# A change to a kernel

A Trainium2 kernel in Tile for eight cores. Each change is traced through the code before it is run; then its result is given, and at the end why.

## The inputs

From the reference program:

~~~python
kernel_name = 'mk_seq_postln_d1_jaxref_r8_cdbf9e'
_drawn_inputs = setup_float32
def setup_float32(seed: int=0):
    np.random.seed(seed)
    _w = jnp.asarray
    def _L0_attn_setup():
        import jax, jax.numpy as jnp
        import numpy as np
        N_HEADS = 16
        HEAD_DIM = 64
        DIM = 128
        BATCH = 2
        SEQ = 256
        key = jax.random.key(0)
        ks = jax.random.split(key, 6)
        hd = N_HEADS * HEAD_DIM
        scale_in = 1.0 / np.sqrt(DIM)
        scale_out = 1.0 / np.sqrt(hd)
        return {'x': jax.random.normal(ks[0], (BATCH, SEQ, DIM), dtype=jnp.float32), 'Wq': jax.random.normal(ks[1], (DIM, hd), dtype=jnp.float32) * scale_in, 'Wk': jax.random.normal(ks[2], (DIM, hd), dtype=jnp.float32) * scale_in, 'Wv': jax.random.normal(ks[3], (DIM, hd), dtype=jnp.float32) * scale_in, 'Wo': jax.random.normal(ks[4], (hd, DIM), dtype=jnp.float32) * scale_out, 'bo': jnp.zeros((DIM,), dtype=jnp.float32)}
    _L0_attn_in = _L0_attn_setup()
    def _L0_ffn_setup():
        import jax, jax.numpy as jnp
        import numpy as np
        TOP_K = 2
        key = jax.random.key(0)
        k1, k2, k3, k4 = jax.random.split(key, 4)
        B, S, H, F, E = (2, 256, 128, 352, 8)
        hidden_states = jax.random.normal(k1, (B, S, H), dtype=jnp.float32)
        wqkv = jax.random.normal(k2, (3 * E, H), dtype=jnp.float32) * 0.02
        w1 = jax.random.normal(k3, (E, 2 * F, H), dtype=jnp.float32) * 0.02
        w2 = jax.random.normal(k4, (E, H, F), dtype=jnp.float32) * 0.02
        return {'hidden_states': hidden_states, 'wqkv': wqkv, 'w1': w1, 'w2': w2}
    _L0_ffn_in = _L0_ffn_setup()
    _d = {'L0_attn_x': _L0_attn_in['x'], 'L0_attn_Wq': _L0_attn_in['Wq'], 'L0_attn_Wk': _L0_attn_in['Wk'], 'L0_attn_Wv': _L0_attn_in['Wv'], 'L0_attn_Wo': _L0_attn_in['Wo'], 'L0_attn_bo': _L0_attn_in['bo'], 'L0_ffn_wqkv': _L0_ffn_in['wqkv'], 'L0_ffn_w1': _L0_ffn_in['w1'], 'L0_ffn_w2': _L0_ffn_in['w2']}
    _x0 = _d['L0_attn_x']
    _d['L0_attn_x'] = jax.random.normal(jax.random.fold_in(jax.random.key(0), 1), (2, 1024, 128), dtype=_x0.dtype)
    del _x0
    return _d
def setup_float32(seed=0):
    import zlib
    import numpy as np
    out = dict(_drawn_inputs(seed))
    spreads = {'L0_attn_bo': (0.0, 0.1)}
    factors = {'L0_ffn_wqkv': 8.0, 'L0_ffn_w1': 8.0, 'L0_ffn_w2': 8.0}
    for name, (base, spread) in spreads.items():
        noise = np.random.default_rng([zlib.crc32(name.encode()), seed]).standard_normal(out[name].shape)
        drawn = base * np.exp(spread * noise) if base else spread * noise
        out[name] = jnp.asarray(drawn.astype(out[name].dtype))
    for name, factor in factors.items():
        out[name] = (out[name] * factor).astype(out[name].dtype)
    return out
def setup_inputs():
    return {k: jnp.asarray(v).astype(jnp.bfloat16) for k, v in setup_float32(0).items()}
~~~

## The kernel

This version passes the check below. Parts that the changes do not touch are left out, as marked.

~~~python
from concourse import bass, mybir
from concourse.kernels.custom_comms.mesh import tile_mesh_allgather_device, tile_mesh_alltoall_device
from concourse.libnrt import PhysicalAddress, get_dma_mask_from_physical, logical_to_physical_core_id
F32, F16, BF16 = mybir.dt.float32, mybir.dt.float16, mybir.dt.bfloat16
ACT = mybir.ActivationFunctionType
ALU = mybir.AluOpType
AX = mybir.AxisListType.X
ENG = mybir.EngineType
def input_shard_spec():
    heads = ("core_b", "hbm")
    return {
        "L0_attn_x": ("core_a", None, None),
        "L0_attn_Wq": (None, heads),
        "L0_attn_Wk": (None, heads),
        "L0_attn_Wv": (None, heads),
        "L0_attn_Wo": (heads, None),
    }
def kernel(tc, ins, outs):
    nc = tc.nc
    x, Wq, Wk, Wv, Wo = (ins["L0_attn_" + n] for n in ("x", "Wq", "Wk", "Wv", "Wo"))
    bo, wqkv, w1, w2 = ins["L0_attn_bo"], ins["L0_ffn_wqkv"], ins["L0_ffn_w1"], ins["L0_ffn_w2"]
    out = outs[0]
# ... lines 23 to 26 left out
    ):
        warm = cp.tile([1, 1], F32, name="warm")
        nc.vector.memset(warm[:], 0.0)
        junk = cp.tile([128, 512], BF16, name="junk")
        nc.vector.memset(junk[:], 0.0)
        xT = cp.tile([128, 1024], BF16, name="xT")
        wq_s = cp.tile([128, 256], BF16, name="wq_s")
        wk_s = cp.tile([128, 256], BF16, name="wk_s")
        wv_s = cp.tile([128, 256], BF16, name="wv_s")
# ... lines 36 to 40 left out
        wo_s = cp.tile([128, 2, 128], BF16, name="wo_s")
        nc.sync.dma_start(out=wo_s[:], in_=Wo[:, :].rearrange("(c p) d -> p c d", p=128))
        bo_s = cp.tile([1, 128], BF16, name="bo_s")
        nc.sync.dma_start(out=bo_s[:], in_=bo[:].unsqueeze(0))
        wr_s = cp.tile([24, 128], BF16, name="wr_s")
        nc.sync.dma_start(out=wr_s[:], in_=wqkv[:, :])
        w1T = cp.tile([128, 1, 5632], BF16, name="w1T")
# ... lines 48 to 50 left out
        w2T = cp.tile([128, 3, 1024], BF16, name="w2T")
# ... lines 52 to 55 left out
        idf = cp.tile([128, 128], F32, name="idf")
        nc.gpsimd.memset(idf[:], 0.0)
        V = cp.tile([128, 8, 4, 65], F16, name="V")
# ... lines 59 to 62 left out
        for i in range(2):
            t = cp.tile([128, 128], BF16, name=f"xm{i}")
            src = x[0, i * 512:(i + 1) * 512, :].rearrange("(p t) d -> t p d", t=4)
            nc.gpsimd.dma_start(out=t[:], in_=src[bass.ds(j, 1), :, :].rearrange("t p d -> (t p) d"))
            xm.append(t[:])
        nc.gpsimd.affine_select(out=idf[:], in_=idf[:], compare_op=ALU.not_equal, fill=1.0, base=0, pattern=[[-1, 128]], channel_multiplier=1)
        idb = cp.tile([128, 128], BF16, name="idb")
        nc.gpsimd.tensor_copy(idb[:], idf[:])
        idh = cp.tile([128, 128], F16, name="idh")
        nc.gpsimd.tensor_copy(idh[:], idf[:])
        ones = cp.tile([1, 128], BF16, name="ones")
        nc.gpsimd.memset(ones[:], 1.0)
        nhalf = cp.tile([128, 1], F32, name="nhalf")
        nc.gpsimd.memset(nhalf[:], -0.5)
        iota = cp.tile([128, 8], F32, name="iota")
        nc.gpsimd.iota(iota[:], pattern=[[1, 8]], base=0, channel_multiplier=0, allow_small_or_imprecise_dtypes=True)
        kT = [cp.tile([128, 1024], F16, name=f"kT{h}") for h in range(2)]
        qT = [cp.tile([128, 1024], F16, name=f"qT{h}") for h in range(2)]
        wrT = cp.tile([128, 24], F32, name="wrT")
        ncs = cp.tile([128, 24], F32, name="ncs")
        mones = cp.tile([128, 128], F32, name="mones")
        nc.gpsimd.memset(mones[:], -1.0)
        send1 = [wp.tile([128, PZ[i] // 128, 128], F16, name=f"send1_{i}") for i in range(NP)]
        recv1 = [wp.tile([128, 4, 128], F16, name=f"recv1_{i}") for i in range(2)]
        send2 = [wp.tile([128, 128], BF16, name=f"send2_{i}") for i in range(2)]
        recv2 = [wp.tile([128, 8, 128], BF16, name=f"recv2_{i}") for i in range(2)]
        rall = wp.tile([128, 32], F32, name="rall")
        for t in recv2:
            nc.gpsimd.memset(t[:], 0.0)
        bads = wp.tile([1, 8, 1], F32, name="bads")
        badi = wp.tile([1, 1], mybir.dt.int32, name="badi")
        shared = [t[:] for t in (*recv1, *recv2, bads)]
        with tc.collective(replica_groups=[list(range(8))], shared_outs=shared, sems=NP + 3) as cc:
            with tc.manual_schedule(engines={ENG.PE, ENG.Activation, ENG.DVE}):
                body(tc, nc, cc, locals())
        v = nc.values_load(badi[0:1, 0:1], min_val=0, max_val=1)
        with tc.If(v > 0, preferred_fallthrough_block=False):
            exact(tc, nc, locals())
PZ = (512, 256, 256)
NP = len(PZ)
Q0 = tuple(sum(PZ[:i]) for i in range(NP))
GRP = (0, 1, 1)
PIECES = ((0,), (1, 2))
TOK = (slice(0, 128), slice(0, 64), slice(64, 128))
FO = (0, 128, 224)
RC = tuple(q // 32 for q in Q0)
POOL_SMALL = 0.12
POOL_MULTS = ((3, 6, 9), (1, 3, 5, 7))
FIN_ACT, LN1_ACT = (0,), ()
LAT = {"PE": 0.2, "ACT": 0.2, "DVE": 0.14, "POOL": 0.12, "SP": 0.0, "DMA": 0.0}
BANKS = {"s": ("s0", "s1"), "b": ("b0", "b1", "b2", "b3")}
WINDOW = {"PE": 0.25, "ACT": 0.3, "DVE": 0.05}
class Tl:
    def __init__(self, ring, shape, dtype=F32):
        self.ring, self.shape, self.dtype, self.ops, self.t = ring, shape, dtype, [], None
class Plan:
    def __init__(self):
        self.ops, self.prod, self.filler = [], {}, None
    def op(self, eng, dur, prio, fn, r=(), w=(), alloc=(), use=(), lat=None):
        deps = [d for k in r for d in self.prod[k]]
        i = len(self.ops)
        tiles = (*alloc, *use)
        for t in tiles:
            t.ops.append(i)
        for t in use:
            deps.append(t.ops[0])
        self.ops.append(dict(eng=eng, dur=dur, prio=prio, fn=fn, deps=sorted(set(deps) - {i}), alloc=alloc, lat=LAT[eng] if lat is None else lat))
        for k in w:
            self.prod.setdefault(k, []).append(i)
        return i
    def fill(self, t, t1, held, keep, end, order):
        count = int((t1 - t - 0.15) / 0.15)
        if count < 1 or t < self.fill_from(end):
            return
        for k in BANKS["b"]:
            us = held[k].ops if k in held else ()
            if k not in keep and all(u in end and end[u] + self.ops[u]["lat"] <= t for u in us):
                h = Tl("b", [128, 512])
                h.bank, held[k] = k, h
                i = len(self.ops)
                self.ops.append(dict(eng="PE", dur=0.14 * count, prio=99, fn=lambda: self.filler(h, count), deps=[], alloc=(), lat=LAT["PE"]))
                end[i] = t + 0.14 * count
                order.append((t, i))
                return
    def fill_from(self, end):
        return max([end.get(i, 1e9) for i in self.prod["last_s"]])
    def ready_at(self, key, t):
        self.op("DMA", 0.0, -100, lambda: None, w=[key], lat=t)
    def run(self):
        n = len(self.ops)
        end, order, done = {}, [], set()
        free, held, pick = {}, {}, {}
        todo = set(range(n))
        while todo:
            best, cands = None, []
            for i in todo:
                o = self.ops[i]
                if any(d not in end for d in o["deps"]):
                    continue
                t = max([free.get(o["eng"], 0.0)] + [end[d] + self.ops[d]["lat"] for d in o["deps"]])
                ok, taken = True, []
                for a in o["alloc"]:
                    best_bank = None
                    for k in BANKS[a.ring]:
                        if k in taken:
                            continue
                        us = held[k].ops if k in held else ()
                        if all(u in end for u in us):
                            f = max([0.0] + [end[u] + self.ops[u]["lat"] for u in us])
                            if best_bank is None or f < best_bank[0]:
                                best_bank = (f, k)
                    if best_bank is None:
                        ok = False
                        break
                    taken.append(best_bank[1])
                    t = max(t, best_bank[0])
                if not ok:
                    continue
                pick[i] = taken
                key = (t, o["prio"], i)
                cands.append(key)
                if best is None or key < best[0]:
                    best = (key, i)
            assert best is not None, [self.ops[i] for i in sorted(todo)][:5]
            t0, i = best[0][0], best[1]
            o = self.ops[i]
            for t, p, q in cands:
                if self.ops[q]["eng"] == o["eng"] and t <= t0 + WINDOW.get(o["eng"], 0.0) and (p, q) < (self.ops[i]["prio"], i):
                    i = q
            t0, o = next(t for t, p, q in cands if q == i), self.ops[i]
            if o["eng"] == "PE" and self.filler:
                self.fill(free.get("PE", 0.0), t0, held, pick.get(i, ()), end, order)
            end[i] = t0 + o["dur"]
            free[o["eng"]] = 0.0 if o["eng"] == "DMA" else end[i]
            for a, k in zip(o["alloc"], pick[i]):
                a.bank, held[k] = k, a
            todo.discard(i)
            order.append((t0, i))
        self.end = end
        return order
def sends(arm, parts, sem):
    base = arm.logical - arm.logical % 8
    src = arm.pa.phys
    taken, res = 0, []
    for rank, s, d, n in parts:
        dst = logical_to_physical_core_id(base + rank, arm.node_id_4, trn_type="TRN2")
        pa = PhysicalAddress.from_phys(dst)
        free = get_dma_mask_from_physical(src, dst) & ~taken
        mine = [e for e in range(16) if free >> e & 1][:n]
        assert len(mine) == n, (src, dst, free)
        mask = sum(1 << e for e in mine)
        taken |= mask
        res.append(bass.RemoteDMATransfer(
            dma_engine_mask=mask, srcs=[s], dsts=[bass.Dst(d, rid=pa.rid, pnc=pa.pnc, write_sem=sem.sem)]))
    return res
BAD_ABOVE = -4095.5
def exact(tc, nc, L):
    g = lambda *ns: [L[n] for n in ns]
    wp, ps, x, out, pid = g("wp", "ps", "x", "out", "pid")
    xT, wq_s, wk_s, wv_s, w1T, w2T, wo_s, bo_s, wrT = g("xT", "wq_s", "wk_s", "wv_s", "w1T", "w2T", "wo_s", "bo_s", "wrT")
    idf, idb, iota, ones, nhalf = g("idf", "idb", "iota", "ones", "nhalf")
    mm, DV, AC, PO = nc.tensor.matmul, nc.vector, nc.scalar, nc.gpsimd
    made = {}
    def sb(name, shape, dtype=F32):
        if name not in made:
            made[name] = wp.tile(list(shape), dtype, name="ex_" + name)
        return made[name]
    bank = [0]
    def psum(shape):
        bank[0] += 1
        return ps.tile(list(shape), F32, name=f"b{bank[0] % 4}")
# ... lines 234 to 238 left out
    for w, d in ((wq_s, q), (wk_s, k)):
        for hp in range(2):
            for c in range(2):
                t = psum([128, 512])
                mm(t[:], lhsT=w[:, hp * 128:(hp + 1) * 128], rhs=xT[:, c * 512:(c + 1) * 512], start=True, stop=True)
                DV.tensor_copy(d[:, hp, c * 512:(c + 1) * 512], t[:])
    for kt in range(8):
        t = psum([128, 256])
        mm(t[:], lhsT=xT[:, kt * 128:(kt + 1) * 128], rhs=wv_s[:], start=True, stop=True)
        DV.tensor_copy(v[:, kt, :], t[:])
    part, allp = sb("part", [128, 8, 256]), sb("allp", [128, 8, 256])
    a, aT, p, pT, nm, rsum, rinv = (sb(n, s) for n, s in (("a", [128, 256]), ("aT", [128, 2, 128]), ("p", [128, 1024]), ("pT", [128, 512]), ("nm", [128, 1]), ("rsum", [128, 1]), ("rinv", [128, 1])))
    pf = part[:].rearrange("p r f -> p (r f)")
    qc = sb("qc", [128, 2, 128])
    with tc.For_i(0, 1024, 128) as q0:
        DV.tensor_copy(qc[:], q[:, :, bass.ds(q0, 128)])
        for h in range(4):
            hp, lo = h // 2, h % 2 * 64
            s = ps.tile([128, 2, 512], F32, name=f"s{h % 2}")
# ... lines 258 to 263 left out
            o = ps.tile([128, 64], F32, name="b0")
            for c in range(2):
                t = ps.tile([128, 512], F32, name=f"b{1 + c}")
# ... lines 267 to 288 left out
    def layernorm(src, dst):
        DV.bn_stats(out=st[:], in_=src)
        DV.bn_aggr(out=mv[:], in_=st[:])
        DV.tensor_scalar(rs[:], mv[:, 1:2], 1e-5, None, op0=ALU.add)
        PO.tensor_tensor(rs[:], rs[:], nhalf[:], op=ALU.pow)
        DV.tensor_scalar(dst, src, mv[:, 0:1], rs[:, 0:1], op0=ALU.subtract, op1=ALU.mult)
    xf, mf = xw[:].rearrange("p u d -> p (u d)"), mine[:]
    with tc.For_i(0, 256, 128) as u0:
# ... lines 297 to 334 left out
        for ex in range(8):
            r, th, hb = psum([128, 128]), sb("th", [128, 384]), sb("hb", [128, 384], BF16)
            hg = ps.tile([128, 2, 512], F32, name=f"s{ex % 2}")
# ... lines 338 to 350 left out
def body(tc, nc, cc, L):
    g = lambda *ns: [L[n] for n in ns]
    cp, wp, ps = g("cp", "wp", "ps")
    warm, junk, xT, wq_s, wk_s, wv_s, w1T, w2T, wo_s, bo_s, wr_s, xm = g("warm", "junk", "xT", "wq_s", "wk_s", "wv_s", "w1T", "w2T", "wo_s", "bo_s", "wr_s", "xm")
    idf, idb, idh, ones, nhalf, iota, V, kT, qT, wrT, ncs, mones = g("idf", "idb", "idh", "ones", "nhalf", "iota", "V", "kT", "qT", "wrT", "ncs", "mones")
    send1, recv1, send2, recv2, rall, out = g("send1", "recv1", "send2", "recv2", "rall", "out")
    mm = nc.tensor.matmul
    DV, AC, PO = nc.vector, nc.scalar, nc.gpsimd
    P = Plan()
    cnt = [0]
    def sb(shape, dtype=F32, name="t"):
        cnt[0] += 1
        return wp.tile(list(shape), dtype, name=f"{name}_{cnt[0]}")
    def get(h):
        if h.t is None:
            h.t = ps.tile(list(h.shape), h.dtype, name=h.bank)
        return h.t
    def op(eng, dur, prio, fn, alloc=(), **kw):
        def go():
            for a in alloc:
                get(a)
            fn()
        return P.op(eng, dur, prio, go, alloc=alloc, **kw)
    dve = lambda n: (64 + n) / 960
    act = lambda n: 0.055 + n / 1200
    cost = {"DVE": dve, "ACT": act}
    def copy(eng):
        return AC.copy if eng == "ACT" else DV.tensor_copy
    for k, t in (("junk", 0.45), ("xT0", 2.7), ("xT1", 4.2), ("wk", 2.85), ("wq", 2.85), ("wv", 3.4), ("wo", 5.0), ("wr", 6.0), ("bo", 6.0), ("w1", 11.0), ("w2", 14.0), ("id", 5.0), ("xm", 8.0)):
        P.ready_at(k, t)
    def proj(w, wn, dst, dn, hp, lo, hi, eng, prio):
        h = Tl("b", [128, hi - lo])
        xs = [f"xT{c}" for c in range(lo // 512, (hi + 511) // 512)]
        def m():
            mm(h.t[:], lhsT=w[:, hp * 128:(hp + 1) * 128], rhs=xT[:, lo:hi], start=True, stop=True)
        def ev():
            o = dst[hp][:, lo:hi]
            if dn == "q":
                p = (512 if lo == 0 else 256) // 4
                o = o.rearrange("c (i t p) -> c i t p", t=4, p=p)
                copy(eng)(o, h.t[:].rearrange("c (i p t) -> c i t p", t=4, p=p))
            else:
                copy(eng)(o, h.t[:])
        op("PE", (hi - lo) / 1700 + 0.03, prio, m, alloc=(h,), r=[wn] + xs)
        ws = [f"{dn}{hp}_{c}" for c in range(lo // 128, hi // 128)]
        op(eng, cost[eng](hi - lo), prio, ev, use=(h,), w=ws)
    def first_q():
        o = qT[0][:, 0:512].rearrange("c (t p) -> c t p", t=4)
        for u, eng in ((0, "DVE"), (1, "ACT")):
            h = Tl("b", [128, 256])
            op("PE", 0.22, -10 + 0.1 * u, lambda u=u, h=h: mm(h.t[:], lhsT=wq_s[:, 0:128], rhs=xT[:, u * 256:u * 256 + 256], start=True, stop=True),
               alloc=(h,), r=["wq", "xT0"])
            op(eng, cost[eng](256), -10 + 0.1 * u, lambda u=u, h=h, eng=eng: copy(eng)(o[:, :, u * 64:u * 64 + 64], h.t[:].rearrange("c (p t) -> c t p", t=4)),
               use=(h,), w=[f"q0_{c}" for c in range(4)])
    def heat(prio, count, n=512):
        h = Tl("b", [128, 512])
        def go():
            for _ in range(count):
                mm(h.t[:, 0:n], lhsT=junk[:, 0:128], rhs=junk[:, 0:n], start=True, stop=True)
        op("PE", 0.43 * count * n / 512, prio, go, alloc=(h,), r=["junk"])
    heat(-20, 5)
    def filler(h, count):
        t = get(h)
        for _ in range(count):
            mm(t[:, 0:256], lhsT=junk[:, 0:128], rhs=junk[:, 0:256], start=True, stop=True)
    P.filler = filler
    def vproj(tp, prio):
        h = Tl("b", [128, 512])
        def m():
            for u in range(2):
                mm(h.t[:, u * 256:(u + 1) * 256], lhsT=xT[:, (2 * tp + u) * 128:(2 * tp + u + 1) * 128], rhs=wv_s[:], start=True, stop=True)
        op("PE", 0.3, prio, m, alloc=(h,), r=["wv", f"xT{tp // 2}"])
        op("DVE", dve(512), prio, lambda: DV.tensor_copy(V[:, 2 * tp:2 * tp + 2, :, 0:64], h.t[:].rearrange("p (t h d) -> p t h d", t=2, h=4)),
           use=(h,), w=[f"V{2 * tp}", f"V{2 * tp + 1}"])
# ... lines 425 to 432 left out
    proj(wk_s, "wk", kT, "k", 1, 0, 512, "DVE", 4.2)
    proj(wq_s, "wq", qT, "q", 1, 0, 512, "DVE", 4.4)
    proj(wk_s, "wk", kT, "k", 1, 512, 1024, "DVE", 8)
    proj(wq_s, "wq", qT, "q", 0, 512, 1024, "DVE", 11)
    proj(wq_s, "wq", qT, "q", 1, 512, 1024, "DVE", 14)
    def prep():
        h = Tl("b", [128, 24], BF16)
        op("PE", 0.07, 12, lambda: nc.tensor.transpose(h.t[:], wr_s[:], idb[0:24, 0:24]), alloc=(h,), r=["wr", "id"])
        op("DVE", dve(24), 12, lambda: DV.tensor_copy(wrT[:], h.t[:]), use=(h,), w=["wrT"])
        c = Tl("b", [128, 24])
        op("PE", 0.25, 13, lambda: mm(c.t[:], lhsT=mones[:], rhs=wrT[:], start=True, stop=True), alloc=(c,), r=["wrT", "id"])
        op("DVE", dve(24), 13, lambda: DV.tensor_copy(ncs[:], c.t[:]), use=(c,), w=["ncs"])
        op("POOL", 0.95, 13, lambda: PO.memset(w2T[0:32, 2, :], 0.0), r=["w2"], w=["w2z"])
    prep()
    units = [(i, hp, k) for i in range(NP) for hp in range(2) for k in range(8 * PZ[i] // 512)]
    asb, aT, av = {}, {}, {}
    def unit(n):
        i, hp, k = u = units[n]
        nk, nq = 512 // PZ[i], PZ[i] // 128
        s = Tl("s", [128, 2, 512])
        kts = [k * nk + c for c in range(nk)]
        p = wp.tile([128, 2, 512], F16, name=f"p_{n % 8}")
        def s_mm():
            for c, kt in enumerate(kts):
                for h in range(2):
                    mm(s.t[:, h, c * PZ[i]:(c + 1) * PZ[i]], lhsT=kT[hp][h * 64:(h + 1) * 64, kt * 128:(kt + 1) * 128],
                       rhs=qT[hp][h * 64:(h + 1) * 64, Q0[i]:Q0[i] + PZ[i]], start=True, stop=True)
        op("PE", 0.37, n - 2, s_mm, alloc=(s,), w=["last_s"] if n == len(units) - 1 else [], r=[f"k{hp}_{kt}" for kt in kts] + [f"q{hp}_{c}" for c in range(Q0[i] // 128, (Q0[i] + PZ[i]) // 128)])
        op("ACT", 0.905, n, lambda: AC.activation(p[:], s.t[:], ACT.Exp, scale=0.125), use=(s,), w=[("p", n)])
        if k == 0:
            av[i, hp] = [Tl("b", [128, 4, 65]) for _ in range(2)] if PZ[i] == 512 else [Tl("b", [128, 2, 2, 65])]
        ts = av[i, hp]
        def av_mm():
            for h in range(2):
                t = get(ts[h])[:] if PZ[i] == 512 else get(ts[0])[:, h]
                for c, kt in enumerate(kts):
                    for qs in range(nq):
                        first = kt == 0 and qs == 0 and (PZ[i] == 512 or h == 0)
                        mm(t[:, qs, :], lhsT=p[:, h, c * PZ[i] + qs * 128:c * PZ[i] + (qs + 1) * 128], rhs=V[:, kt, 2 * hp + h, :],
                           start=first, stop=(kt == 7), skip_group_check=True)
        kw = dict(alloc=tuple(ts)) if k == 0 else dict(use=tuple(ts))
        op("PE", 0.29, n + 0.5, av_mm, r=[("p", n)] + [f"V{kt}" for kt in kts], w=[("av", i, hp)], **kw)
    def norm(i, hp, prio):
        nq = PZ[i] // 128
        if hp == 0:
            asb[i] = sb([128, 2, nq, 2, 64], F16, "asb")
        a = asb[i]
        ts = av[i, hp]
        if PZ[i] == 512:
            for h in range(2):
                c = RC[i] + (hp * 2 + h) * 4
                r = rall[:, c:c + 4]
                op("DVE", 0.09, prio, lambda h=h, r=r: DV.reciprocal(r, ts[h].t[:, :, 64]), use=(ts[h],), r=[("av", i, hp)], w=[("rc", i, hp, h), "rall"])
                op("DVE", dve(256), prio, lambda h=h, r=r: DV.tensor_tensor(a[:, hp, :, h, :], ts[h].t[:, :, 0:64], r.unsqueeze(2).to_broadcast([128, 4, 64]), op=ALU.mult),
                   use=(ts[h],), r=[("rc", i, hp, h)], w=[("a", i, hp)])
        else:
            c = RC[i] + hp * 4
            r = rall[:, c:c + 4].rearrange("p (h q) -> p h q", h=2)
            op("DVE", 0.09, prio, lambda: DV.reciprocal(r, ts[0].t[:, :, :, 64]), use=(ts[0],), r=[("av", i, hp)], w=[("rc", i, hp), "rall"])
            op("DVE", dve(256), prio, lambda: DV.tensor_tensor(a[:, hp].rearrange("p q h d -> p h q d"), ts[0].t[:, :, :, 0:64], r.unsqueeze(3).to_broadcast([128, 2, 2, 64]), op=ALU.mult),
               use=(ts[0],), r=[("rc", i, hp)], w=[("a", i, hp)])
    def transp(i, hp, prio, eng="DVE"):
        nq = PZ[i] // 128
        h = Tl("b", [128, nq, 128], F16)
        aT[i, hp] = sb([128, nq, 128], F16, "aT")
        def tr():
            for qs in range(nq):
                nc.tensor.transpose(h.t[:, qs, :], asb[i][:, hp, qs, :, :].rearrange("p h d -> p (h d)"), idh[:])
        op("PE", 0.068 * nq, prio, tr, alloc=(h,), r=[("a", i, hp), "id"])
        op(eng, cost[eng](128 * nq), prio, lambda: copy(eng)(aT[i, hp][:], h.t[:]), use=(h,), w=[("aT", i, hp)])
    def wo_send(i, prio, eng="DVE"):
        nq = PZ[i] // 128
        h = Tl("b", [128, nq, 128])
        def wo():
            for qs in range(nq):
                for hp in range(2):
                    mm(h.t[:, qs, :], lhsT=aT[i, hp][:, qs, :], rhs=wo_s[:, hp, :], start=(hp == 0), stop=(hp == 1))
        def snd():
            for arm in tc.SwitchCoreId([ENG.Pool], n=256):
                r = arm.logical % 8
                jj, b4 = r % 4, r - r % 4
                if PZ[i] == 512:
                    src = [send1[i][:, k, :] for k in range(4)]
                else:
                    src = [send1[i][(k % 2) * 64:(k % 2) * 64 + 64, k // 2, :] for k in range(4)]
                cc.remote_dma_fused(sends(arm, [(b4 + k, src[k], recv1[GRP[i]][TOK[i], jj, :], 4) for k in range(4)], cc.sems[i]))
        op("PE", 0.068 * 2 * nq, prio, wo, alloc=(h,), r=[("aT", i, 0), ("aT", i, 1), "wo"])
        op(eng, cost[eng](128 * nq), prio, lambda: copy(eng)(send1[i][:], h.t[:]), use=(h,), w=[("s1", i)])
        op("POOL", 0.4, prio, snd, r=[("s1", i)], w=[("snd", i)], lat=1.2)
        op("DMA", 0.05, prio + 0.3, lambda: cc.wait_inc(cc.sems[i], 16, acquire=[recv1[GRP[i]][TOK[i]]]), r=[("snd", i)], w=[("rcv", i)])
    lnt = {}
    def layernorm(src, dst, tag, n, prio, r, use, w, on_act=False):
        st, mv, ve, rs = lnt[tag] = [sb([n, c], name="ln") for c in (6, 2, 1, 1)]
        op("DVE", dve(128), prio, lambda: DV.bn_stats(out=st[:], in_=src()), r=r, use=use, w=[(tag, 0)])
        op("DVE", 0.08, prio, lambda: DV.bn_aggr(out=mv[:], in_=st[:]), r=[(tag, 0)], w=[(tag, 1)])
        op("DVE", 0.07, prio, lambda: DV.tensor_scalar(ve[:], mv[:, 1:2], 1e-5, None, op0=ALU.add), r=[(tag, 1)], w=[(tag, 2)])
        op("POOL", 0.53, prio, lambda: PO.tensor_tensor(rs[:], ve[:], nhalf[0:n, :], op=ALU.pow), r=[(tag, 2)], w=[(tag, 3)])
        if on_act:
            nm, nb = sb([n, 1], name="ln"), sb([n, 1], name="ln")
            op("POOL", POOL_SMALL, prio, lambda: PO.tensor_scalar(nm[:], mv[:, 0:1], -1.0, None, op0=ALU.mult), r=[(tag, 1)], w=[(tag, 4)])
            op("POOL", POOL_SMALL, prio, lambda: PO.tensor_tensor(nb[:], nm[:], rs[:], op=ALU.mult), r=[(tag, 3), (tag, 4)], w=[(tag, 5)])
# ... lines 534 to 537 left out
    zts = {}
    def ln1(i, prio, raw=False):
        n = 128
        z = Tl("b", [n, 128])
        def z0():
            mm(z.t[:], lhsT=ones[:, 0:n], rhs=bo_s[:], start=True, stop=False)
            mm(z.t[:], lhsT=idb[:], rhs=xm[i], start=False, stop=False)
        def z1():
            for k in range(4):
                mm(z.t[:], lhsT=idh[:], rhs=recv1[i][:, k, :], start=False, stop=(k == 3))
# ... lines 548 to 553 left out
            op("PE", 0.12, prio, lambda: nc.tensor.transpose(h2.t[:], zs[:], idf[0:n, 0:n]), alloc=(h2,), r=[("zs", i), "id"])
# ... lines 555 to 559 left out
        op("PE", 0.12, prio, lambda: nc.tensor.transpose(h.t[:], x1[i][:], idf[0:n, 0:n]), alloc=(h,), r=[("x1", i), "id"])
# ... lines 561 to 563 left out
    def router(i, prio, use_exp):
        n = 128
        h = Tl("b", [n, 24])
        T = lambda s=(n, 8, 8), d=F32: sb(s, d, "r")
        B3 = [n, 8, 8]
        K = lambda k: ("r", i, k)
# ... lines 570 to 573 left out
        def dv(n_, fn, r, w, pr=prio):
            op("DVE", dve(n_), pr, fn, r=[K(x) for x in r], w=[K(w)])
# ... lines 576 to 607 left out
        def po(fn, r, w):
            op("POOL", POOL_SMALL, prio, fn, r=[K(x) for x in r], w=[K(w)])
# ... lines 610 to 616 left out
    hsb = {}
    def ffn_slot(i, chunks, ring, silu, prio, after=(), on_pool=()):
        n, half = 128, 2
        groups = [chunks[q:q + half] for q in range(0, len(chunks), half)]
        h = Tl(ring, [128, len(groups), 2, 256])
        for gi, cs in enumerate(groups):
            slot_part(i, h, gi, cs, silu, prio + 0.02 * gi, after, (cs[0][0] * 3 + cs[0][1]) // 2 in on_pool)
    def slot_part(i, h, gi, cs, silu, prio, after, on_pool):
        n = 128
        N = n * len(cs)
        A = lambda w: h.t[:, gi, w, 0:N]
        th, hb = sb([128, N], name="th"), sb([128, N], BF16, "h")
        def hm():
            for w in range(2):
                for q, (e, c) in enumerate(cs):
                    o = e * 704 + w * 352 + FO[c]
                    mm(A(w)[:, q * n:(q + 1) * n], lhsT=w1T[:, 0, o:o + 128], rhs=x1Tb[i][:], start=True, stop=True)
# ... lines 634 to 637 left out
        if on_pool:
            tb, gb = sb([128, N], BF16, "tb"), sb([128, N], BF16, "gb")
            op("ACT", act(N), prio, lambda: AC.activation(tb[:], A(0), ACT.Silu), use=(h,), r=["tab", (tag, "pe")], w=[tag])
            op("ACT", act(N), prio, lambda: AC.copy(gb[:], A(1)), use=(h,), r=[(tag, "pe")], w=[tag])
            op("POOL", 0.1 + 0.0022 * N, prio, lambda: PO.tensor_tensor(hb[:], tb[:], gb[:], op=ALU.mult), r=[tag], w=ws)
        elif silu:
            op("ACT", act(N), prio, lambda: AC.activation(th[:], A(0), ACT.Silu), use=(h,), r=["tab", (tag, "pe")], w=[tag])
            op("DVE", dve(N), prio, lambda: DV.tensor_tensor(hb[:], th[:], A(1), op=ALU.mult), use=(h,), r=[tag], w=ws)
        else:
            u = sb([128, N], name="u")
            op("ACT", act(N), prio, lambda: AC.activation(th[:], A(0), ACT.Tanh, scale=0.5), use=(h,), r=[(tag, "pe")], w=[tag])
            op("DVE", dve(N), prio, lambda: DV.scalar_tensor_tensor(u[:], th[:], 1.0, A(0), op0=ALU.add, op1=ALU.mult), use=(h,), r=[tag], w=[(tag, "u")])
            op("DVE", dve(N), prio, lambda: DV.scalar_tensor_tensor(hb[:], u[:], 0.5, A(1), op0=ALU.mult, op1=ALU.mult), use=(h,), r=[(tag, "u")], w=ws)
        for q, c in enumerate(cs):
            hsb[i, c] = hb[:, q * n:(q + 1) * n]
    def ffn(i, prio, step, rings, pool=()):
        half = 2
        ch = [(e, c) for e in range(8) for c in range(3)]
        k, q, o = 0, 0, 0
        while k < 24:
            ring = rings[q % len(rings)]
            m = min(half * (2 if ring == "s" else 1), 24 - k)
            ffn_slot(i, ch[k:k + m], ring, True, prio + step * k, after=[("p", len(units) - 3)], on_pool=pool)
            k, q = k + m, q + 1
            while o < 8 and 3 * (o + 2) <= k:
                ffn_o(i, (o, o + 1), prio + step * (k + 3), on_pe=True)
                o += 2
        ffn_y(i, list(range(8)), prio + step * 24)
    def ffn_o(i, es, prio, on_pe=False):
        n = 128
        t = Tl("b", [n, len(es), 128])
        def om():
            for q, e in enumerate(es):
                for c in range(3):
                    mm(t.t[:, q, :], lhsT=hsb[i, (e, c)], rhs=w2T[:, c, e * 128:(e + 1) * 128], start=(c == 0), stop=(c == 2))
        op("PE", 0.067 * 3 * len(es), prio, om, alloc=(t,), r=[("h", i, e, c) for e in es for c in range(3)] + ["w2z"] + ([] if on_pe else [("gate", i)]))
        if on_pe:
            ob = sb([n, len(es), 128], BF16, "ob")
            for q, e in enumerate(es):
                op("ACT", act(128), prio, lambda q=q, e=e: AC.activation(ob[:, q, :], t.t[:, q, :], ACT.Copy, scale=gate[i][:, e:e + 1]), use=(t,), r=[("gate", i)], w=[("ob", i, e)])
                osb[i, e] = ob[:, q, :]
            return
        for q, e in enumerate(es):
            a, ka = acc.get(i, (x1[i], ("x1", i)))
            b = sb([n, 128], name="acc")
            op("DVE", 0.27, prio, lambda q=q, e=e, a=a, b=b: DV.scalar_tensor_tensor(b[:], t.t[:, q, :], gate[i][:, e:e + 1], a[:], op0=ALU.mult, op1=ALU.add),
               use=(t,), r=[ka, ("gate", i)], w=[("acc", i, e)])
            acc[i] = (b, ("acc", i, e))
    osb, ys = {}, {}
    def ffn_y(i, es, prio):
        n, ne = 128, len(es)
        a, ka = acc.get(i, (x1[i], ("x1", i)))
        y = ys[i] = Tl("b", [n, 128])
        op("PE", 0.27, prio, lambda: mm(y.t[:], lhsT=idf[:], rhs=a[:], start=True, stop=False), alloc=(y,), r=[ka, ("ob", i, es[0])])
        def add(q):
            for u in (q, q + 1):
                mm(y.t[:], lhsT=idb[:], rhs=osb[i, es[u]], start=False, stop=(u == ne - 1))
        for q in range(0, ne, 2):
            op("PE", 0.14, prio, lambda q=q: add(q), use=(y,), r=[("ob", i, es[q]), ("ob", i, es[q + 1])], w=[("y", i)])
    def fin(i, prio):
        if i in ys:
            y = ys[i]
            layernorm(lambda: y.t[:], send2[i][:], f"b{i}", 128, prio, [("y", i)], (y,), [("s2", i)], on_act=(i in FIN_ACT))
        else:
            a, ka = acc[i]
            layernorm(lambda: a[:], send2[i][:], f"b{i}", 128, prio, [ka], (), [("s2", i)])
        def snd():
            for arm in tc.SwitchCoreId([ENG.Pool], n=256):
                r = arm.logical % 8
                cc.remote_dma_fused(sends(arm, [(0, send2[i][:], recv2[i][:, r, :], 8)], cc.sems[NP + i]))
                if r == 0 and i == 1:
                    cc.wait_inc(cc.sems[NP + i], 64, acquire=[recv2[i][:]])
        def wait():
            if i < 1:
                for arm in tc.SwitchCoreId([ENG.Pool], n=256):
                    if arm.logical % 8 == 0:
                        cc.wait_inc(cc.sems[NP + i], 64, acquire=[recv2[i][:]])
        def store():
            o = out[:, i * 512:(i + 1) * 512, :].rearrange("b (p t) d -> p b (t d)", t=4)
            nc.sync.dma_start(out=o, in_=recv2[i][:].rearrange("p (b t) d -> p b (t d)", b=2))
        op("POOL", 0.4, prio, snd, r=[("s2", i)], w=[("g", i)], lat=1.5)
        op("POOL", 0.5, prio + 0.1, wait, r=[("g", i)], w=[("gw", i)])
        op("SP", 0.6, prio + 0.2, store, r=[("gw", i)])
    def flags(prio):
        fa, fb, fn, bad = sb([128, 32], name="fl"), sb([128, 32], name="fl"), sb([128, 1], name="fl"), sb([1, 1], name="fl")
        bads, badi = g("bads", "badi")
        op("DVE", 0.1, prio, lambda: DV.tensor_scalar(fa[:], rall[:], 4.0, None, op0=ALU.is_le), r=["rall"], w=["fa"])
        op("DVE", 0.15, prio, lambda: DV.scalar_tensor_tensor(fb[:], rall[:], 1.0 / 60000.0, fa[:], op0=ALU.is_ge, op1=ALU.mult, accum_out=fn[:]), r=["fa"], w=["fn"])
        h = Tl("b", [1, 1])
        op("PE", 0.07, prio, lambda: mm(h.t[:], lhsT=fn[:], rhs=mones[:, 0:1], start=True, stop=True), alloc=(h,), r=["fn"])
        op("DVE", 0.07, prio, lambda: DV.tensor_scalar(bad[:], h.t[:], BAD_ABOVE, None, op0=ALU.is_gt), use=(h,), w=["bad"])
        sem = cc.sems[NP + 2]
        op("POOL", 1.0, prio, lambda: cc.remote_dma_broadcast_einops(bads[:], bad[:], remote_sem=sem, repeat="R p f -> S p R f"), r=["bad"], w=["bads"], lat=2.0)
        op("DMA", 0.05, prio + 0.3, lambda: cc.wait_inc(sem, 16, acquire=[bads[:]]), r=["bads"], w=["badw"])
        op("DVE", 0.08, prio + 9, lambda: DV.tensor_reduce(badi[:], bads[:].rearrange("p r f -> p (r f)"), op=ALU.max, axis=AX), r=["badw"])
    for n in range(len(units)):
        unit(n)
    norm(0, 0, 8)
    norm(0, 1, 15)
    norm(1, 0, 19)
    norm(1, 1, 22)
    norm(2, 0, 27)
    norm(2, 1, 30)
    transp(0, 0, 10)
    transp(0, 1, 15)
    transp(1, 0, 21)
    transp(1, 1, 22.5)
    transp(2, 0, 28)
# ... lines 746 to 749 left out
    ln1(0, 19)
    router(0, 21, True)
    junk1 = sb([1, 1], name="junk1")
    op("ACT", 1.35, 31.1, lambda: AC.activation(junk1[:], warm[:], ACT.Silu), r=["exp_done", ("p", len(units) - 1)], w=["tab"])
    ffn(0, 31.5, 0.06, ("s", "b"), POOL_MULTS[0])
    ln1(1, 32, raw=True)
    router(1, 32.1, False)
    ffn(1, 36, 0.05, ("s", "b"), POOL_MULTS[1])
    flags(31)
    fin(0, 35.5)
    fin(1, 38)
    for t, i in P.run():
        P.ops[i]["fn"]()
~~~

## The check

Each version is built for the chip and then run in the instruction-level simulator with its race detector on. The run must end, and the outputs must be finite and agree with the reference within bounds. A version can fail by a data race, a semaphore race, a deadlock, NaN or inf, wrong values, a read of memory that it has not written, or a refusal by the build. The simulator fills memory that was never written with NaN and refuses most reads of bytes that still belong to an earlier tile. Tile gives a tile its slot at its first write; tiles of one tag take their slots in the order in which the code first writes them, while other ready work may be reordered; a deadlock over slots is found when the kernel is built. The race detector takes semaphore waits and drains, with what follows from them, as order. Queue order serves between TensorE's matmuls and transposes, except in the row-tile case below; on another engine it does not order a compute instruction's write after an earlier compute instruction's read, whatever the distance. It also counts as data races, when nothing orders them, two engines on one PSUM bank and 32-partition quadrant, reads included; two matmuls from different row tiles of one tiling mode into one bank and quadrant; and two Pool instructions in which different Q7 cores both read or both write the same 16 partitions, the cores being counted from each operand's start partition. A wait on an engine's compute instruction covers its earlier compute instructions. Most reads of SBUF or PSUM bytes last written under another tensor's name are refused, padding included.

## Change 1, to the kernel above

~~~diff
--- before.py
+++ after.py
@@ -112,6 +112,19 @@
 LAT = {"PE": 0.2, "ACT": 0.2, "DVE": 0.14, "POOL": 0.12, "SP": 0.0, "DMA": 0.0}
 BANKS = {"s": ("s0", "s1"), "b": ("b0", "b1", "b2", "b3")}
 WINDOW = {"PE": 0.25, "ACT": 0.3, "DVE": 0.05}
+PRIO = {
+-20: 21.223, -10: -7.708, -9.9: -7.663, -8: -9.674, -7: -9.633, -2: -4.157, -1: -15.336, 0: 0.257, 0.5: -5.309, 1: 4.008, 1.2: 2.797, 1.5: 8.079, 2:
+7.262, 2.5: -11.083, 3: -7.857, 3.5: 33.219, 4: -1.465, 4.2: 4.856, 4.4: -7.168, 4.5: 7.989, 5: -0.589, 5.5: 32.134, 6: 2.936, 6.5: 22.007, 7: 13.641,
+7.5: 15.768, 8: 10.351, 8.5: 0.306, 9: 32.483, 9.5: 32.822, 10: 2.148, 10.5: 3.194, 11: 18.74, 11.5: -0.203, 12: 15.598, 12.5: 22.436, 13: 0.316,
+13.5: 24.492, 14: 15.943, 14.5: 36.164, 15: 12.857, 15.3: 19.822, 15.5: 20.251, 16: 9.844, 16.5: 29.047, 17: -3.217, 17.5: 25.98, 18: -20.384, 18.5:
+20.483, 19: 23.635, 19.01: 19.147, 19.5: 27.19, 20: 22.691, 20.5: 27.17, 21: 19.887, 21.5: 29.089, 22: 23.991, 22.5: 40.571, 22.8: 13.5, 23: 20.636,
+23.5: 29.832, 24: 26.035, 24.5: 19.157, 25: 24.386, 25.5: 30.984, 26: 24.761, 26.5: 25.227, 27: 27.18, 27.5: 52.603, 28: 20.576, 28.5: 22.32, 29:
+26.474, 29.5: 26.035, 30: 11.092, 30.3: 34.857, 30.5: 33.235, 31: 18.258, 31.1: 28.727, 31.3: 25.586, 31.5: 31.887, 31.52: 1.575, 31.74: 34.675,
+31.86: 35.505, 31.88: 20.485, 32: 24.482, 32.04: -12.101, 32.1: 0.529, 32.22: 30.373, 32.24: 35.137, 32.4: 29.98, 32.46: 47.009, 32.58: 45.114, 32.6:
+40.493, 32.76: 32.169, 32.82: 42.109, 32.94: 27.567, 33.12: 22.87, 35.5: 30.339, 35.6: 20.142, 35.7: 23.159, 36: 29.238, 36.02: 0.316, 36.2: 59.906,
+36.3: 30.861, 36.32: 20.034, 36.45: 33.679, 36.5: 20.053, 36.6: 32.404, 36.62: 21.233, 36.75: 15.953, 36.8: 37.34, 36.9: 19.777, 36.92: 27.17, 37.05:
+-5.421, 37.1: 21.485, 37.2: 24.751, 37.35: 60.441, 38: -8.584, 38.1: 19.963, 38.2: 26.015, 40: 12.159
+}
 class Tl:
     def __init__(self, ring, shape, dtype=F32):
         self.ring, self.shape, self.dtype, self.ops, self.t = ring, shape, dtype, [], None
@@ -119,6 +132,7 @@
     def __init__(self):
         self.ops, self.prod, self.filler = [], {}, None
     def op(self, eng, dur, prio, fn, r=(), w=(), alloc=(), use=(), lat=None):
+        prio = PRIO.get(round(prio, 4), prio)
         deps = [d for k in r for d in self.prod[k]]
         i = len(self.ops)
         tiles = (*alloc, *use)
@@ -149,55 +163,56 @@
     def ready_at(self, key, t):
         self.op("DMA", 0.0, -100, lambda: None, w=[key], lat=t)
     def run(self):
-        n = len(self.ops)
-        end, order, done = {}, [], set()
-        free, held, pick = {}, {}, {}
-        todo = set(range(n))
-        while todo:
-            best, cands = None, []
-            for i in todo:
-                o = self.ops[i]
-                if any(d not in end for d in o["deps"]):
-                    continue
-                t = max([free.get(o["eng"], 0.0)] + [end[d] + self.ops[d]["lat"] for d in o["deps"]])
-                ok, taken = True, []
+        ops, end, order = self.ops, {}, []
+        n = len(ops)
+        free, held = {}, {}
+        left, users, dep_t = [len(o["deps"]) for o in ops], [[] for _ in ops], [0.0] * n
+        for i, o in enumerate(ops):
+            for d in o["deps"]:
+                users[d].append(i)
+        ready = {i for i in range(n) if not left[i]}
+        while ready:
+            banks = {}
+            for k in (*BANKS["s"], *BANKS["b"]):
+                us = held[k].ops if k in held else ()
+                if all(u in end for u in us):
+                    banks[k] = max([0.0] + [end[u] + ops[u]["lat"] for u in us])
+            best, cands, pick = None, [], {}
+            for i in ready:
+                o = ops[i]
+                t = max(free.get(o["eng"], 0.0), dep_t[i])
+                taken = []
                 for a in o["alloc"]:
-                    best_bank = None
-                    for k in BANKS[a.ring]:
-                        if k in taken:
-                            continue
-                        us = held[k].ops if k in held else ()
-                        if all(u in end for u in us):
-                            f = max([0.0] + [end[u] + self.ops[u]["lat"] for u in us])
-                            if best_bank is None or f < best_bank[0]:
-                                best_bank = (f, k)
-                    if best_bank is None:
-                        ok = False
+                    fits = [(banks[k], k) for k in BANKS[a.ring] if k in banks and k not in taken]
+                    if not fits:
                         break
-                    taken.append(best_bank[1])
-                    t = max(t, best_bank[0])
-                if not ok:
+                    f, k = min(fits, key=lambda fk: fk[0])
+                    taken.append(k)
+                    t = max(t, f)
+                if len(taken) < len(o["alloc"]):
                     continue
                 pick[i] = taken
-                key = (t, o["prio"], i)
-                cands.append(key)
-                if best is None or key < best[0]:
-                    best = (key, i)
-            assert best is not None, [self.ops[i] for i in sorted(todo)][:5]
-            t0, i = best[0][0], best[1]
-            o = self.ops[i]
-            for t, p, q in cands:
-                if self.ops[q]["eng"] == o["eng"] and t <= t0 + WINDOW.get(o["eng"], 0.0) and (p, q) < (self.ops[i]["prio"], i):
-                    i = q
-            t0, o = next(t for t, p, q in cands if q == i), self.ops[i]
-            if o["eng"] == "PE" and self.filler:
-                self.fill(free.get("PE", 0.0), t0, held, pick.get(i, ()), end, order)
+                cands.append((t, o["prio"], i))
+            assert cands
+            t0, _, i = min(cands)
+            eng = ops[i]["eng"]
+            lim = t0 + WINDOW.get(eng, 0.0)
+            _, i, t0 = min((p, q, t) for t, p, q in cands if t <= lim and ops[q]["eng"] == eng)
+            o = ops[i]
+            if eng == "PE" and self.filler:
+                self.fill(free.get("PE", 0.0), t0, held, pick[i], end, order)
             end[i] = t0 + o["dur"]
-            free[o["eng"]] = 0.0 if o["eng"] == "DMA" else end[i]
+            free[eng] = 0.0 if eng == "DMA" else end[i]
             for a, k in zip(o["alloc"], pick[i]):
                 a.bank, held[k] = k, a
-            todo.discard(i)
+            ready.discard(i)
+            for u in users[i]:
+                left[u] -= 1
+                dep_t[u] = max(dep_t[u], end[i] + o["lat"])
+                if not left[u]:
+                    ready.add(u)
             order.append((t0, i))
+        assert all(i in end for i in range(n))
         self.end = end
         return order
 def sends(arm, parts, sem):
@@ -445,31 +460,36 @@
         op("POOL", 0.95, 13, lambda: PO.memset(w2T[0:32, 2, :], 0.0), r=["w2"], w=["w2z"])
     prep()
     units = [(i, hp, k) for i in range(NP) for hp in range(2) for k in range(8 * PZ[i] // 512)]
-    asb, aT, av = {}, {}, {}
+    asb, aT, av, ring, seen = {}, {}, {}, [0], {}
     def unit(n):
         i, hp, k = u = units[n]
         nk, nq = 512 // PZ[i], PZ[i] // 128
         s = Tl("s", [128, 2, 512])
         kts = [k * nk + c for c in range(nk)]
-        p = wp.tile([128, 2, 512], F16, name=f"p_{n % 8}")
+        p = []
         def s_mm():
             for c, kt in enumerate(kts):
                 for h in range(2):
                     mm(s.t[:, h, c * PZ[i]:(c + 1) * PZ[i]], lhsT=kT[hp][h * 64:(h + 1) * 64, kt * 128:(kt + 1) * 128],
                        rhs=qT[hp][h * 64:(h + 1) * 64, Q0[i]:Q0[i] + PZ[i]], start=True, stop=True)
         op("PE", 0.37, n - 2, s_mm, alloc=(s,), w=["last_s"] if n == len(units) - 1 else [], r=[f"k{hp}_{kt}" for kt in kts] + [f"q{hp}_{c}" for c in range(Q0[i] // 128, (Q0[i] + PZ[i]) // 128)])
-        op("ACT", 0.905, n, lambda: AC.activation(p[:], s.t[:], ACT.Exp, scale=0.125), use=(s,), w=[("p", n)])
+        def exp():
+            p.append(wp.tile([128, 2, 512], F16, name=f"p_{ring[0] % 8}"))
+            ring[0] += 1
+            AC.activation(p[0][:], s.t[:], ACT.Exp, scale=0.125)
+        op("ACT", 0.905, n, exp, use=(s,), w=[("p", n)])
         if k == 0:
             av[i, hp] = [Tl("b", [128, 4, 65]) for _ in range(2)] if PZ[i] == 512 else [Tl("b", [128, 2, 2, 65])]
         ts = av[i, hp]
         def av_mm():
+            seen[i, hp] = seen.get((i, hp), 0) + nk
             for h in range(2):
                 t = get(ts[h])[:] if PZ[i] == 512 else get(ts[0])[:, h]
                 for c, kt in enumerate(kts):
                     for qs in range(nq):
                         first = kt == 0 and qs == 0 and (PZ[i] == 512 or h == 0)
-                        mm(t[:, qs, :], lhsT=p[:, h, c * PZ[i] + qs * 128:c * PZ[i] + (qs + 1) * 128], rhs=V[:, kt, 2 * hp + h, :],
-                           start=first, stop=(kt == 7), skip_group_check=True)
+                        mm(t[:, qs, :], lhsT=p[0][:, h, c * PZ[i] + qs * 128:c * PZ[i] + (qs + 1) * 128], rhs=V[:, kt, 2 * hp + h, :],
+                           start=first, stop=(seen[i, hp] == 8 and c == nk - 1), skip_group_check=True)
         kw = dict(alloc=tuple(ts)) if k == 0 else dict(use=tuple(ts))
         op("PE", 0.29, n + 0.5, av_mm, r=[("p", n)] + [f"V{kt}" for kt in kts], w=[("av", i, hp)], **kw)
     def norm(i, hp, prio):
@@ -689,9 +709,11 @@
         a, ka = acc.get(i, (x1[i], ("x1", i)))
         y = ys[i] = Tl("b", [n, 128])
         op("PE", 0.27, prio, lambda: mm(y.t[:], lhsT=idf[:], rhs=a[:], start=True, stop=False), alloc=(y,), r=[ka, ("ob", i, es[0])])
+        added = []
         def add(q):
             for u in (q, q + 1):
-                mm(y.t[:], lhsT=idb[:], rhs=osb[i, es[u]], start=False, stop=(u == ne - 1))
+                added.append(u)
+                mm(y.t[:], lhsT=idb[:], rhs=osb[i, es[u]], start=False, stop=(len(added) == ne))
         for q in range(0, ne, 2):
             op("PE", 0.14, prio, lambda q=q: add(q), use=(y,), r=[("ob", i, es[q]), ("ob", i, es[q + 1])], w=[("y", i)])
     def fin(i, prio):
@@ -727,7 +749,7 @@
         op("PE", 0.07, prio, lambda: mm(h.t[:], lhsT=fn[:], rhs=mones[:, 0:1], start=True, stop=True), alloc=(h,), r=["fn"])
         op("DVE", 0.07, prio, lambda: DV.tensor_scalar(bad[:], h.t[:], BAD_ABOVE, None, op0=ALU.is_gt), use=(h,), w=["bad"])
         sem = cc.sems[NP + 2]
-        op("POOL", 1.0, prio, lambda: cc.remote_dma_broadcast_einops(bads[:], bad[:], remote_sem=sem, repeat="R p f -> S p R f"), r=["bad"], w=["bads"], lat=2.0)
+        op("POOL", 1.0, prio, lambda: cc.remote_dma_broadcast_einops(bads[:], bad[:], remote_sem=sem, repeat="R p f -> S p R f"), r=["bad", ("snd", NP - 1)], w=["bads"], lat=2.0)
         op("DMA", 0.05, prio + 0.3, lambda: cc.wait_inc(sem, 16, acquire=[bads[:]]), r=["bads"], w=["badw"])
         op("DVE", 0.08, prio + 9, lambda: DV.tensor_reduce(badi[:], bads[:].rearrange("p r f -> p (r f)"), op=ALU.max, axis=AX), r=["badw"])
     for n in range(len(units)):
~~~

### Trace

**Step 1, the hunks.**
- Hunk 1: `PRIO`, a table from old planner priority to new. It touches no memory, only issue order.
- Hunk 2: `Plan.op` applies `PRIO.get(round(prio, 4), prio)`.
- Hunk 3: `run` is rewritten with `ready`, `left`, `users`, `dep_t` and a per-turn `banks` dictionary. It picks PSUM bank names s0, s1, b0 to b3.
- Hunk 4: `unit` creates its `p_` tile inside `exp`, numbered by `ring[0] % 8`; `stop` comes from the count `seen`.
- Hunk 5: in `ffn_y`, `stop` comes from `len(added) == ne`.
- Hunk 6: the flags broadcast gains the dependency `("snd", NP - 1)`.

**Step 2, is the new `run` still a legal order?** An operation enters `ready` only when `left[u]` reaches 0, and `left` starts at `len(o["deps"])`. `deps` is `sorted(set(deps) - {i})`, so each predecessor counts once and `users` holds one entry per edge. `dep_t[u]` takes the maximum of `end[i] + o["lat"]`, which is the old expression. The choice is `min(cands)` on (t, prio, i), then the least (p, q) of that engine with `t <= lim`; the old loop found the same minimum. Bank choice takes the first least f among free names, as the old strict `<` did. The final `assert all(i in end ...)` catches anything left over. Only priorities and the dependency added in hunk 6 can change the order, and every order chosen is topological.

**Step 3, fillers.** `fill` appends to `self.ops`, which is the list `ops`, so index i is valid. `left`, `users` and `dep_t` are shorter, but a filler index is never looked up there: only `end[i]` is set. `pick[i]` is passed as `keep`, so a filler does not take the bank about to be allocated. `banks` is rebuilt at each turn, so a bank given to a filler is seen as held by a tile with empty `ops`, free at once. The filler writes on PE, and the next holder's first write is also on PE. Closed.

**Step 4, PSUM holders under any priority.** All operations are registered before `run`, so `held[k].ops` lists every user of a tile. A bank is offered only if `all(u in end for u in us)`, and `P.run()` is emitted in selection order. So the next holder's first write always comes after the previous holder's last use in code order, and the tile framework adds the waits. `s_mm` uses row tiles 0 and 64 (`kT[hp][h * 64:...]`), but h indexes `s.t[:, h, ...]`, 512 fp32 = 2048 bytes, so the row tiles stay in different banks. No bank conflict comes from the reorder.

**Step 5, accumulation order.** Could the k=1 multiplication of a pair now precede k=0, which carries `first`? k=0 has `alloc=ts`, later ones `use=ts`, and `use` adds `deps.append(t.ops[0])`, the k=0 operation. So start is first. With PZ 512, nk=1: `seen` runs 1, 2, ..., 8 in issue order and `stop` is set at 8, for every qs and h. With PZ 256, nk=2: `seen` runs 2, 4, 6, 8 and `stop` is set on c=1 of the last one issued. The Trainium skill's PSUM page says one start clears the bits of the whole bank and later matmuls overwrite where clear; the 256 shape starts only at h=0, kt=0, qs=0, so the h=1 half overwrites on its first touch. Sums do not depend on order beyond rounding.

**Step 6, `ffn_y`.** The first matmul has `start=True` and allocates y; each `add` uses y, so it follows. Four `add` calls give `added` lengths 1 to 8, and `stop` falls on the last one issued. `("y", i)` lists all four, so the final layernorm waits for all of them. That settles it.

**Step 7, the `p_` tiles.** `p = []` is per call; `exp` appends and `av_mm` reads `p[0]`. `av_mm` has `r=[("p", n)]`, so `exp` has been emitted before it and the list is filled. `ring[0]` is a list in `body`; `ffn_slot`'s parameter `ring` and `ffn`'s own variable are local to those functions. Numbering by issue gives p_0 to p_7, then p_0 again at the ninth exp issued, so tags are first written in code order. With the table, units issue out of order: unit 11's `s_mm` has old priority 9, now 32.483, and unit 12's has 10, now 2.148. The old `n % 8` could have reused a name too early; issue numbering always reuses the oldest.

**Step 8, can exp run eight ahead of a starved `av_mm`?** The planner does not model the `p_` slots. If the ninth exp were emitted before the `av_mm` reading the first, ACT would wait for a PE instruction that might sit behind an `s_mm` waiting for that exp: a deadlock. Candidates are unit 3 (3.5 to 33.219), unit 9 (32.822), unit 22 (40.571) and unit 27 (52.603). Priority matters only inside `WINDOW["PE"] = 0.25`; otherwise the earliest start wins. Each exp costs 0.905 on ACT and there are two s names, so one `s_mm` of 0.37 goes per period, leaving about 0.53 for PE, and one other `av_mm` takes 0.29.
- Unit 3: the projections and `vproj` (about 0.3 each) are a finite backlog. When unit 8's `av_mm` (8.5 to 0.306) takes the other two b banks, with `av[0, 0]` still holding two, other work that must allocate a b bank cannot be a candidate, so unit 3 likely gets a gap.
- Unit 22: eight periods leave about 4.3; eight other `av_mm` take 2.3, and transposes and `wo` work roughly 1 to 2, part of it delayed by banks and latency.
- Unit 27: four units have a higher number.

The starvation looks shorter than eight exps, but it is estimated, not proved, and lines 425 to 432 and 746 to 749 are unseen.

**Step 9, cross-core order.** Every core emits the same order. `snd` of `fin(1)` on core 0 waits inline for 64 (`cc.wait_inc(cc.sems[NP + i], 64, ...)`). Could that hold back core 0's flags broadcast while another core's DVE waits on `bads`? Flags need "rall", some short operations and snd 2. `fin(1)` needs `ffn(1)`, which needs `ln1(1)` and its receive, which follow snd 2 by microseconds. POOL has no window, so the broadcast, ready earlier, is picked earlier. Each wait follows its own send in one common topological order, so no cycle forms. `("snd", NP - 1)` must exist when `flags` is called; `wo_send` is the only printed writer and its calls lie in lines left out, before `flags(31)`. Semaphores are one per piece, as before.

**Step 10, unstated data order.** Reads rely on keys: q, k and V chunks, "w2z", ("gate", i), ("h", ...). The tiles from `sb` have unique names, so a reorder reuses none. "tab" waits for the last unit's exp by number, which may not be the last issued; that costs table loads only, since the Trainium skill's ScalarE page says a load is placed before each activation that needs one. Parts of `ln1`, `router` and `slot_part` are not printed.

**Step 11, weighing.** No certain fault is found. The riskiest access is the reuse of a `p_` slot by exp; `ring[0] % 8` makes the reused slot the oldest, and the PE gaps should have read it by then. The remaining risk is a deadlock over those slots. The forecast is a pass.

Verdict before the run: it passes the check (chance of passing: 82 in 100).

### Result

The version passed the check.

## Why change 1 passed

A near version deadlocked:

~~~text
concourse.bass_interp.DeadlockException: Deadlock detected!
Tile p_6_203 (needed by I-1003, InstActivation from kernel.py::476) is waiting for a slot of tag 'p_6' (without tag= or offset=, a tile's tag is its name) of pool 'work' (bufs=1); all of that tag's slots are held by p_6_211.
Tile s0_1020 (needed by I-1021, InstMatmult from kernel.py::473) is waiting for a slot of tag 's0' (without tag= or offset=, a tile's tag is its name) of pool 'ps' (bufs=1); all of that tag's slots are held by s0_990.
If the tiles on a line above must be live at the same time, raise bufs= for their tag or give some of them another tag.
[cut]
~~~

From that version to this one (the hunks that bear on the fault; one other is left out):

~~~diff
--- before.py
+++ after.py
@@ -461,5 +461,5 @@
     prep()
     units = [(i, hp, k) for i in range(NP) for hp in range(2) for k in range(8 * PZ[i] // 512)]
-    asb, aT, av = {}, {}, {}
+    asb, aT, av, ring, seen = {}, {}, {}, [0], {}
     def unit(n):
         i, hp, k = u = units[n]
@@ -467,5 +467,5 @@
         s = Tl("s", [128, 2, 512])
         kts = [k * nk + c for c in range(nk)]
-        p = wp.tile([128, 2, 512], F16, name=f"p_{n % 8}")
+        p = []
         def s_mm():
             for c, kt in enumerate(kts):
@@ -474,9 +474,14 @@
                        rhs=qT[hp][h * 64:(h + 1) * 64, Q0[i]:Q0[i] + PZ[i]], start=True, stop=True)
         op("PE", 0.37, n - 2, s_mm, alloc=(s,), w=["last_s"] if n == len(units) - 1 else [], r=[f"k{hp}_{kt}" for kt in kts] + [f"q{hp}_{c}" for c in range(Q0[i] // 128, (Q0[i] + PZ[i]) // 128)])
-        op("ACT", 0.905, n, lambda: AC.activation(p[:], s.t[:], ACT.Exp, scale=0.125), use=(s,), w=[("p", n)])
+        def exp():
+            p.append(wp.tile([128, 2, 512], F16, name=f"p_{ring[0] % 8}"))
+            ring[0] += 1
+            AC.activation(p[0][:], s.t[:], ACT.Exp, scale=0.125)
+        op("ACT", 0.905, n, exp, use=(s,), w=[("p", n)])
         if k == 0:
             av[i, hp] = [Tl("b", [128, 4, 65]) for _ in range(2)] if PZ[i] == 512 else [Tl("b", [128, 2, 2, 65])]
         ts = av[i, hp]
         def av_mm():
+            seen[i, hp] = seen.get((i, hp), 0) + nk
             for h in range(2):
                 t = get(ts[h])[:] if PZ[i] == 512 else get(ts[0])[:, h]
@@ -484,6 +489,6 @@
                     for qs in range(nq):
                         first = kt == 0 and qs == 0 and (PZ[i] == 512 or h == 0)
-                        mm(t[:, qs, :], lhsT=p[:, h, c * PZ[i] + qs * 128:c * PZ[i] + (qs + 1) * 128], rhs=V[:, kt, 2 * hp + h, :],
-                           start=first, stop=(kt == 7), skip_group_check=True)
+                        mm(t[:, qs, :], lhsT=p[0][:, h, c * PZ[i] + qs * 128:c * PZ[i] + (qs + 1) * 128], rhs=V[:, kt, 2 * hp + h, :],
+                           start=first, stop=(seen[i, hp] == 8 and c == nk - 1), skip_group_check=True)
         kw = dict(alloc=tuple(ts)) if k == 0 else dict(use=tuple(ts))
         op("PE", 0.29, n + 0.5, av_mm, r=[("p", n)] + [f"V{kt}" for kt in kts], w=[("av", i, hp)], **kw)
~~~

The weak place is the ring of eight `p_` slots, which the planner does not model. `PRIO` makes exps issue out of unit number. There are 32 units, so `p_6` belongs to units 6, 14, 22 and 30, whose exps have priorities 2.936, 15.943, 23.991 and 11.092; unit 30 can overtake unit 22.

In the near version `name=f"p_{n % 8}"` was fixed when `unit` ran. The message shows the younger `p_6_211` holding the slot that the exp I-1003 needs for `p_6_203`. Likely the pair is units 22 and 30: the exp waits for an `av_mm` that reads `p_6_211`, further on in the PE order behind I-1021, and I-1021 waits for `s0_990`, likely the scores that I-1003 must read.

The passing version creates the tile inside `exp`, with `ring[0] % 8` counted at issue. The ninth exp reuses the slot of the oldest, and the pass shows that the wait for its reader closed no cycle. `av_mm` follows through `("p", n)` and reads `p[0]`.

The kernel before the change also had `n % 8`; there the exp priority was n, which favours issue in unit order. The deciding rule, from the check and the message: a slot is free only once its holder's readers are done, and a wait for it that closes a cycle is a deadlock.

On a chip. No chip run of this version is shown, and a pass in the simulator leaves that open.

The trace in hindsight. The forecast was right. Step 7 decided it: naming by issue reuses the oldest slot, while `n % 8` "could have reused a name too early", which is what the near version's message shows.

Step 9 is false in "`snd` of `fin(1)` on core 0 waits inline for 64": `cc.wait_inc` by default executes nothing and holds no engine; later accesses of `recv2` wait.

Step 8's list of starved readers leaves out unit 5 (5.5 to 32.134) and unit 14 (36.164), and its PE gap was an estimate. The pass settles that no exp ran too far ahead on this table; other tables are not run. Steps 8 to 10 leaned in part on lines left out, `wo_send` calls among them.

To carry over. When a change reorders issue by a priority table, check that every ring name a scheduler does not model is numbered at issue, not at registration, and that each slot's last reader is issued before its next writer.
